# A change to a kernel

A Trainium2 kernel in raw Bass. Each change is traced through the code before it is run; then its result is given, and at the end why.

## The inputs

From the reference program:

~~~python
kernel_name = 'mk_adj_resnorm_d2_adj_r2_5c8205'
~~~

The reference program's inputs, by name, type and shape:

~~~text
x: float32 [2048, 256]
adj: int32 [2048, 2048]
nodemask: int32 [2048]
L0_gnn_h_target: float32 [2048, 256]
L0_gnn_ln1_scale: float32 [256]
L0_gnn_ln1_bias: float32 [256]
L0_gnn_Wq: float32 [256, 256]
L0_gnn_bq: float32 [256]
L0_gnn_Wk: float32 [256, 256]
L0_gnn_bk: float32 [256]
L0_gnn_Wv: float32 [256, 256]
L0_gnn_bv: float32 [256]
L0_gnn_Wo: float32 [256, 256]
L0_gnn_bo: float32 [256]
L0_gnn_ln2_scale: float32 [256]
L0_gnn_ln2_bias: float32 [256]
L0_gnn_W1: float32 [256, 1024]
L0_gnn_W2: float32 [1024, 256]
L1_gnn_W_w: float32 [256, 256]
L1_gnn_W_b: float32 [256]
L1_gnn_a: float32 [64, 1]
~~~

## The kernel

This version passes the check below. Parts that the changes do not touch are left out, as marked.

~~~python
import concourse.bass as bass
from concourse import mybir
from contextlib import ExitStack
P = 128
N = 2048
D = 256
H = 8
HD = D // H
NT = N // P
NC = D // P
FF = 4 * D
NF = FF // P
VW = HD + 1
PAIRS = NT // 2
NU = NT * NT
NV = NU + 6
NS = 2 * H
EPS = 1e-5
NEG = -1e30
EMPTY = -1e29
SLOPE = 0.2
# ... lines 22 to 28 stand in the diff
        def sb(name, shape, dt=f32):
            return ctx.enter_context(nc.sbuf_tensor(name, shape, dt))
        def pb(name, shape):
            return ctx.enter_context(nc.psum_tensor(name, shape, f32))
        def sem(name):
            return ctx.enter_context(nc.semaphore(name))
        xs = sb("xs", [P, NT, D])
        ht = sb("ht", [P, NT, D])
        krows = sb("krows", [P, NT, D])
        vrows = sb("vrows", [P, NT, H * VW])
        qT = sb("qT", [P, NT, NC, P])
        macc = sb("macc", [P, NT, H])
        vmean = sb("vmean", [P, D])
        k_dram = [nc.dram_tensor(f"k_dram{l}", (N, D), f32).ap() for l in range(2)]
        v_dram = [nc.dram_tensor(f"v_dram{l}", (N, H * VW), f32).ap() for l in range(2)]
# ... lines 44 to 59 left out
        s1c = sb("s1c", [P, NC])
        b1c = sb("b1c", [P, NC])
        bqc = sb("bqc", [P, NC])
        bhc = sb("bhc", [P, NC])
        nmi = sb("nmi", [P, NT], i32)
        tm = sb("tm", [P, NT])
        identf = sb("identf", [P, P])
        identb = sb("identb", [P, P], bf16)
        negi = sb("negi", [P, 4, P], bf16)
        onesm = sb("onesm", [P, P])
# ... lines 70 to 78 stand in the diff
        mrow = sb("mrow", [P, NU + 1], i32)
        invalid = sb("invalid", [P, NU + 1])
        tile4 = sb("tile4", [1, NU // 2 + 1, 4], i32)
        col4 = sb("col4", [1, NU // 2, 4], i32)
# ... lines 83 to 99 stand in the diff
        incl = sb("incl", [P, NT])
        tmp16 = sb("tmp16", [P, 2, NT])
        inclq = sb("inclq", [P, 3])
        t3 = sb("t3", [1, 1])
        xn = [sb(f"xn{r}", [P, 2, D]) for r in range(2)]
        hT = [sb(f"hT{r}", [P, 2, NC, P]) for r in range(2)]
        bhm = sb("bhm", [P, NC, P])
        ctx, group = ExitStack(), ctx
# ... lines 108 to 116 stand in the diff
        t0 = sb("t0", [1, NV])
        t1 = sb("t1", [1, NV])
        t2 = sb("t2", [1, NV])
        ctx.close()
# ... lines 121 to 123 left out
        Oacc = sb("Oacc", [P, NT, H * VW])
        ctx = ExitStack()
        urow = [sb(f"urow{r}", [P, 2], i32) for r in range(2)]
        vrow = [sb(f"vrow{r}", [P, 1], i32) for r in range(2)]
        uinv = [sb(f"uinv{r}", [P, 1]) for r in range(2)]
        Kg = [sb(f"Kg{r}", [P, D]) for r in range(2)]
        Vg = [sb(f"Vg{r}", [P, H * VW]) for r in range(2)]
        Mg = [sb(f"Mg{r}", [P, P], i32) for r in range(2)]
        Mb = [sb(f"Mb{r}", [P, P], bf16) for r in range(2)]
        qz = [sb(f"qz{r}", [P, H, P]) for r in range(2)]
        KTs = [sb(f"KTs{r}", [P, D]) for r in range(2)]
        Z = [sb(f"Z{r}", [P, H * P]) for r in range(2)]
        Y = sb("Y", [P, H * P])
        Pr = [sb(f"Pr{r}", [P, H * P]) for r in range(2)]
        PTs = [sb(f"PTs{r}", [P, H * P]) for r in range(2)]
        mu = sb("mu", [P, H])
        old = [sb(f"old{r}", [P, H]) for r in range(2)]
        dm = [sb(f"dm{r}", [P, H]) for r in range(2)]
        ea = [sb(f"ea{r}", [P, H]) for r in range(2)]
        ctx.close()
        ctx = ExitStack()
# ... lines 145 to 152 stand in the diff
        y = sb("y", [P, 2, D])
        yx = sb("yx", [P, 2, D])
        ctxT = sb("ctxT", [P, 2, NC, P])
        yT = sb("yT", [P, NC, 2, P])
# ... lines 157 to 162 left out
        pS = [pb(f"pS{r}", [P, H * P]) for r in range(2)]
        pPT = pb("pPT", [P, H * P])
        pKT = pb("pKT", [P, 512])
        pO = pb("pO", [P, 512])
        ld_x, ld_h, ld_w, ld_small = sem("ld_x"), sem("ld_h"), sem("ld_w"), sem("ld_small")
        ld_late = sem("ld_late")
        adj_ld = [sem(f"adj_ld{r}") for r in range(AR)]
        adj_used, consts, dconsts, waug = sem("adj_used"), sem("consts"), sem("dconsts"), sem("waug")
        ve_ready, rstd_ready = sem("ve_ready"), sem("rstd_ready")
        xn_ready, xn_used, ht_done = sem("xn_ready"), sem("xn_used"), sem("ht_done")
        tx_ready, hT_ready, hT_used = sem("tx_ready"), sem("hT_ready"), sem("hT_used")
        kvp_ready, kv_done = sem("kvp_ready"), sem("kv_done")
        qp_ready, q_done = sem("qp_ready"), sem("q_done")
        kv_stored = [sem("kv_stored0"), sem("kv_stored1")]
        any_ready, pos_ready, pay_ready = sem("any_ready"), sem("pos_ready"), sem("pay_ready")
        oh_ready, oh_used, idx_ready = sem("oh_ready"), sem("oh_used"), sem("idx_ready")
        done_ready, rows_ready = sem("done_ready"), sem("rows_ready")
# ... lines 180 to 183 left out
        S = []
        for l in range(2):
            S.append({n: sem(f"{n}_{l}") for n in (
                "k_got0", "k_got1", "v_got0", "v_got1", "m_got0", "m_got1", "q_got0", "q_got1",
                "listed", "vlisted", "mask_ready", "kt_ready", "kt_done", "s_ready", "s_free",
                "y_ready", "z_ready", "exp_done", "ea_done", "pt_ready", "pt_done",
                "pv_done", "merged", "q_clear")})
        M = [{n: sem(f"{n}_m{l}") for n in (
            "w8_ready", "ctx_ready", "ctxT_ready", "ctxT_done", "wo_ready", "ve_ready",
            "rstd_ready", "y_ready", "yT_ready", "yT_done", "h1_ready", "h1_done", "ff_ready",
# ... lines 194 to 199 left out
        def load4(engine, table, p, top):
            return nc.values_load_multi_w_load_instructions(
                table[0:1, ds(p, 1), :].rearrange("o p f -> o (p f)"), engines=[engine], min_val=0,
                max_val=top)[1]
        def wait_alone(e, semaphore, value):
            e.wait_ge(semaphore, value)
            e.sem_inc(carrier, 1)
        def heads(ap, w):
            return ap.rearrange("p (h w) -> p h w", w=w)
        def values(ap):
            return heads(ap, VW)[:, :, 0:HD]
        def store_rows(g, l, j, n):
            g.dma_start(k_dram[l].rearrange("(p a) w -> p a w", a=NT)[:, ds(j, n), :],
                        krows[:, ds(j, n), :]).then_inc(kv_stored[l], 16)
            g.dma_start(v_dram[l].rearrange("(p a) w -> p a w", a=NT)[:, ds(j, n), :],
                        vrows[:, ds(j, n), :]).then_inc(kv_stored[l], 16)
        def mean_part(j):
            return qT[:, ds(j, 1), :, :].rearrange("p o c t -> p (o c t)")
        SMALL = 16 * 15
        def sync_attention(sp, l):
            s = S[l]
            np_ = sp.value_load(npair[0:1, 0:1], min_val=1, max_val=NU // 2)
            def bring(u, r, j):
                sp.wait_ge(s["s_ready"], u + 1)
                for a in range(4):
                    rows = slice(HD * a, HD * a + HD)
                    sp.dma_start(qz[r][rows, a:H:4, :],
                                 qT[rows, ds(j, 1), :, :].rearrange("p o c t -> p (o c) t")
                                 ).then_inc(s[f"q_got{r}"], 16)
            sp.wait_ge(s["q_clear"], 1)
            tiles = load4(mybir.EngineType.SP, tile4, 0, NT - 1)
            bring(0, 0, tiles[2])
            bring(1, 1, tiles[3])
            with sp.Fori(0, np_) as p:
                tiles = load4(mybir.EngineType.SP, tile4, p + 1, NT - 1)
                bring(p * 2 + 2, 0, tiles[2])
                bring(p * 2 + 3, 1, tiles[3])
# ... lines 237 to 239 left out
        def _(sp):
            sp.dma_start(xs[:, :, :], x.rearrange("(p a) d -> p a d", a=NT)).then_inc(ld_x, 16)
            sp.dma_start(ht[:, :, :], h_target.rearrange("(p a) d -> p a d", a=NT)).then_inc(ld_h, 16)
# ... lines 243 to 245 left out
            with sp.Fori(1, NT // AR) as it:
                for r in range(AR):
                    sp.wait_ge(adj_used, it * AR + (r + 1 - AR))
                    sp.dma_start(adjb[r][:, :], adj_v[:, ds(it * AR + r, 1), :].rearrange(
# ... lines 250 to 253 left out
            with sp.Fori(0, PAIRS) as i:
# ... lines 255 to 260 left out
            with sp.Fori(0, PAIRS) as i:
# ... lines 262 to 265 left out
        def pool_attention(g, l):
            s = S[l]
            np_ = g.value_load(npair[0:1, 0:1], min_val=1, max_val=NU // 2)
            def sources(u, r, c):
                wait_alone(g, s["mask_ready"], u + 1)
                wait_alone(g, s["kt_ready"], u + 1)
                g.tensor_copy(urow[r][:, 0:1], srow[:, ds(c, 1)])
                g.tensor_copy(uinv[r][:, :], invalid[:, ds(c, 1)])
                g.tensor_copy(urow[r][:, 1:2], mrow[:, ds(c, 1)]).then_inc(s["listed"], 1)
                wait_alone(g, s["listed"], u + 1)
                g.indirect_dma_start(Mg[r][:, :], None, adj_s,
                                     bass.IndirectOffsetOnAxis(ap=urow[r][:, 1:2], axis=0)
                                     ).then_inc(s[f"m_got{r}"], 16)
                g.indirect_dma_start(Kg[r][:, :], None, k_dram[l],
                                     bass.IndirectOffsetOnAxis(ap=urow[r][:, 0:1], axis=0)
                                     ).then_inc(s[f"k_got{r}"], 16)
            def gather_values(r):
                g.indirect_dma_start(Vg[r][:, :], None, v_dram[l],
                                     bass.IndirectOffsetOnAxis(ap=vrow[r][:, 0:1], axis=0)
                                     ).then_inc(s[f"v_got{r}"], 16)
            def source_values(u, r, c):
                wait_alone(g, s["pv_done"], u + 1)
# ... lines 288 to 304 stand in the diff
            sources(3, 1, third)
            with g.Fori(0, np_) as p:
                columns = load4(mybir.EngineType.Pool, col4, p, NU)
                sources(p * 2 + 4, 0, columns[2])
                source_values(p * 2 + 1, 1, columns[0])
                sources(p * 2 + 5, 1, columns[3])
                source_values(p * 2 + 2, 0, columns[1])
# ... lines 312 to 317 left out
        def _(g):
            g.memset(identf[:, :], 0.0)
            g.memset(before[:, :], 1.0)
            g.memset(onesm[:, :], 1.0 / N)
# ... lines 322 to 337 stand in the diff
                            base=0, pattern=[[-1, P]], channel_multiplier=1)
# ... lines 339 to 346 stand in the diff
            g.drain()
            with g.Fori(0, NT // AR) as it:
                for k in range(AR):
                    j = it * AR + k
                    row = ht[:, ds(j, 1), :].rearrange("p o d -> p (o d)")
                    g.wait_ge(xn_ready, j + 1)
                    g.tensor_tensor(row, xn[k % 2][:, 1, :], s1bc[:, :], ALU.mult)
                    g.drain().then_inc(ht_done, 1)
                    g.tensor_tensor(row, row, bobc[:, :], ALU.add)
                wait_alone(g, kv_done, it * AR + (AR + 2))
                store_rows(g, 0, it * AR, AR)
# ... lines 358 to 362 left out
            def average(i):
                for k in range(2):
                    mine = Oacc[:, ds(i * 2 + k, 1), :].rearrange("p o w -> p (o w)")
                    g.tensor_tensor(heads(ctxr[:, k, :], HD), values(mine),
                                    w8[:, ds(i * 2 + k, 1), :].rearrange("p o h -> p (o h)")
                                    .unsqueeze(2).broadcast_to([P, H, HD]), ALU.mult)
                    g.tensor_tensor(heads(tmpr[:, k, :], HD), heads(vmean[:, :], HD),
                                    e8[:, ds(i * 2 + k, 1), :].rearrange("p o h -> p (o h)")
                                    .unsqueeze(2).broadcast_to([P, H, HD]), ALU.mult)
                g.drain()
                g.tensor_tensor(ctxr[:, :, :], ctxr[:, :, :], tmpr[:, :, :], ALU.add
                                ).then_inc(m["ctx_ready"], 1)
            def rsqrt(count):
                g.wait_ge(m["ve_ready"], count)
                g.tensor_tensor(rstd[:, 0:2], ve[:, 0:2], nhalf[:, 0:2], ALU.pow
                                ).then_inc(m["rstd_ready"], 1)
            def residual(i):
                g.wait_ge(m["y_ready"], i + 1)
                g.tensor_tensor(yx[:, :, :], y[:, :, :], xs[:, ds(i * 2, 2), :], ALU.add
# ... lines 382 to 388 left out
            g.memset(qrow[:, :, 1:D:HD], 1.0)
# ... lines 390 to 392 left out
            g.memset(krows[:, :, 0:D:HD], 1.0).then_inc(consts, 1)
            residual(0)
            rsqrt(2)
            with g.Fori(1, PAIRS - 1) as i:
# ... lines 397 to 408 left out
            with g.Fori(0, PAIRS) as i:
                for k in range(2):
                    last = g.tensor_tensor(heads(mean_part(i * 2 + k), HD), heads(vmean[:, :], HD),
# ... lines 412 to 414 left out
            with g.Fori(0, PAIRS) as i:
                pair = ds(i * 2, 2)
                wait_alone(g, m["ve_ready"], i + 1)
                g.tensor_tensor(rstd[:, pair], ve[:, pair], nhalf[:, 0:2], ALU.pow)
                g.drain()
                g.tensor_tensor(shift[:, pair], negmean[:, pair], rstd[:, pair], ALU.mult
                                ).then_inc(m["rstd_ready"], 1)
        def bcast(ap):
            return ap.partition_broadcast(P)
        def act_attention(act, l):
# ... lines 425 to 431 left out
            def keys(u, r):
                act.wait_ge(s["kt_ready"], u + 3)
                act.wait_ge(s["s_ready"], u + 1)
                act.activation(KTs[r][:, :], pKT[:, 0:D], ACT.Copy).then_inc(s["kt_done"], 1)
            def slope(u, r):
                act.wait_ge(s["s_ready"], u + 3)
                act.wait_ge(s["s_free"], u + 2)
                act.activation(Y[:, :], pS[r][:, :], ACT.Copy, scale=SLOPE).then_inc(s["y_ready"], 1)
            def weights(u, r):
                act.wait_ge(s["z_ready"], u + 3)
# ... lines 442 to 444 left out
            def transposed(u, r):
                act.wait_ge(s["pt_ready"], u + 3)
                act.wait_ge(s["pv_done"], u + 1)
                act.activation(PTs[r][:, :], pPT[:, :], ACT.Copy).then_inc(s["pt_done"], 1)
# ... lines 449 to 454 left out
            with act.Fori(0, np_) as p:
# ... lines 456 to 463 left out
        def _(act):
            def small(dst, src):
                act.dma_start(dst, src).then_inc(ld_small, 16)
            for c in range(NC):
                rows = slice(P * c, P * c + P)
# ... lines 469 to 471 left out
            small(s1c[:, :], ln1_sc)
            small(b1c[:, :], ln1_bc)
            small(bqc[:, :], bqc_d)
# ... lines 475 to 481 left out
            for q in range(4):
                small(acol[HD * q:HD * (q + 1), :], att_a)
# ... lines 484 to 488 left out
            act.dma_start(wwT[:, :, 0:D], WwT.rearrange("(c p) n -> p c n", p=P)).then_inc(ld_late, 16)
            act.dma_start(s2bc[:, :], bcast(ln2_s)).then_inc(ld_late, 16)
            act.dma_start(b2bc[:, :], bcast(ln2_b)).then_inc(ld_late, 16)
# ... lines 492 to 520 stand in the diff
            m = M[0]
            act.preload_act_table(ACT.Gelu_apprx_tanh)
            def turned(i, src, dst, ready, done):
                act.wait_ge(m[ready], i + 1)
                act.activation(dst, src, ACT.Copy).then_inc(m[done], 1)
            def turned_ctx(i):
                turned(i, pS[0][:, 0:512], ctxT[:, :, :, :].rearrange("p k c t -> p (k c t)"),
                       "ctxT_ready", "ctxT_done")
            def turned_y(i):
                turned(i, pS[1][:, 0:512], yT[:, :, :, :].rearrange("p c k t -> p (c k t)"),
                       "yT_ready", "yT_done")
            def turned_x1(i):
                act.wait_ge(m["x1_ready"], i + 1)
                act.activation(xs[:, ds(i * 2, 2), :], x1s[:, :, :], ACT.Copy)
                turned(i, pKT[:, :], x1T[:, :, :, :].rearrange("p k c t -> p (k c t)"),
                       "x1T_ready", "x1T_done")
            def turned_q(i):
                turned(i, pKT[:, :], qT[:, ds(i * 2, 2), :, :].rearrange("p k c t -> p (k c t)"),
                       "qrT_ready", "qT_done")
            def gelu(i):
                for f in range(NF // 2):
                    act.wait_ge(m["h1_ready"], i * (NF // 2) + (f + 1))
                    act.activation(h1[:, 2 * f:2 * f + 2, :].rearrange("p f t -> p (f t)"),
                                   (pS[1][:, 512:1024], pPT[:, 0:512])[f % 2],
# ... lines 545 to 551 left out
            with act.Fori(1, PAIRS - 1) as i:
# ... lines 553 to 566 left out
            def exponentials(i):
                e = vrows[:, ds(i * 2, 2), 0:D]
                wait_alone(act, m["c_ready"], i + 1)
                act.activation(e, krows[:, ds(i * 2, 2), :], ACT.Relu, scale=-1.0
                               ).then_inc(m["relu_done"], 1)
                wait_alone(act, m["relu_done"], i + 1)
                act.activation(e, e, ACT.Exp, scale=-1.0).then_inc(m["exp_ready"], 1)
            def normalised(i):
                wait_alone(act, m["rstd_ready"], i + 1)
                for k in range(2):
                    j = i * 2 + k
                    last = act.activation(krows[:, ds(j, 1), :], ht[:, ds(j, 1), :], ACT.Identity,
                                          bias=shift[:, ds(j, 1)], scale=rstd[:, ds(j, 1)])
                last.then_inc(m["out_ready"], 1)
            exponentials(0)
            with act.Fori(0, PAIRS - 1) as i:
                exponentials(i + 1)
                normalised(i)
            normalised(PAIRS - 1)
# ... lines 586 to 599 stand in the diff
                v.wait_ge(s[f"m_got{r}"], half * 16 + 16)
                v.wait_ge(s["s_ready"], u + 1)
                v.tensor_scalar(Mb[r][:, :], Mg[r][:, :], 0.0, uinv[r][:, 0:1], ALU.is_equal, ALU.max
                                ).then_inc(s["mask_ready"], 1)
            def leak(u, r):
                v.wait_ge(s["y_ready"], u + 1)
                v.wait_ge(s["exp_done"], u + 1)
                v.tensor_tensor(Z[r][:, :], pS[r][:, :], Y[:, :], ALU.max).then_inc(s["s_free"], 1)
            def add(u, j):
                mine = per_tile(Oacc, j)
                v.wait_ge(s["pv_done"], u + 3)
                v.tensor_tensor(mine, mine, pO[:, 0:H * VW], ALU.add).then_inc(s["merged"], 1)
            def rescale(u, r, j):
                mine = per_tile(Oacc, j)
                v.wait_ge(s["ea_done"], u + 2)
                v.tensor_tensor(heads(mine, VW), heads(mine, VW),
                                ea[r][:, :].unsqueeze(2).broadcast_to([P, H, VW]), ALU.mult)
            def step(u, r, tiles):
                scores = Z[r] if l else pS[r]
                v.wait_ge(s["s_free" if l else "s_ready"], u + 3)
                v.tensor_reduce(mu[:, :], heads(scores[:, :], P), AX.X, ALU.max)
                kept = per_tile(macc, tiles[2])
# ... lines 622 to 624 left out
                rescale(u - 2, r, tiles[0])
                v.drain()
                v.wait_ge(s["exp_done"], u + 1)
                v.tensor_tensor(dm[r][:, :], old[r][:, :], kept, ALU.subtract)
                v.tensor_tensor(heads(Z[r][:, :], P), heads(scores[:, :], P),
                                kept.unsqueeze(2).broadcast_to([P, H, P]), ALU.subtract
                                ).then_inc(s["z_ready"], 1)
                add(u - 2, tiles[0])
# ... lines 633 to 638 left out
            with v.Fori(0, np_) as p:
                tiles = load4(mybir.EngineType.DVE, tile4, p, NT - 1)
                for r in range(2):
                    mask(p * 2 + (r + 2), r, p + 1)
                    step(p * 2 + r, r, tiles[r:r + 3])
            tiles = load4(mybir.EngineType.DVE, tile4, np_, NT - 1)
            for r in range(2):
                v.drain()
                rescale(np_ * 2 + (r - 2), r, tiles[r])
                v.drain()
                add(np_ * 2 + (r - 2), tiles[r])
        def averaging_weights(v, ready):
            sums = Oacc[:, :, :].rearrange("p j (h w) -> p j h w", w=VW)[:, :, :, HD]
            v.tensor_scalar(e8[:, :, :], macc[:, :, :], EMPTY, None, ALU.is_lt)
            v.drain()
            v.tensor_tensor(l8[:, :, :], e8[:, :, :], sums, ALU.add)
            v.tensor_scalar(w8[:, :, :], e8[:, :, :], -1.0, 1.0, ALU.mult, ALU.add)
# ... lines 656 to 658 left out
            v.tensor_tensor(w8[:, :, :], w8[:, :, :], l8[:, :, :], ALU.mult).then_inc(ready, 1)
        def statistics(v, rows, ready):
            v.drain()
            for k in range(2):
                v.bn_stats(stats[:, k, :], rows[:, k, :])
# ... lines 664 to 667 left out
            v.tensor_scalar(ve[:, 0:2], mv[:, 0:2, 1], EPS, None, ALU.add).then_inc(ready, 1)
        def between(v):
            m = M[0]
            def norm2(i, count):
# ... lines 672 to 675 left out
                v.wait_ge(m["rstd_ready"], count)
# ... lines 677 to 688 left out
            def norm3(i, count):
# ... lines 690 to 694 left out
                v.wait_ge(m["rstd_ready"], count)
# ... lines 696 to 714 left out
            v.wait_ge(consts, 2)
# ... lines 716 to 724 left out
            v.tensor_copy(vmean[:, :], pS[0][:, 0:D])
        def ending(v):
            m = M[1]
            def average(i):
                for k in range(2):
                    j = ds(i * 2 + k, 1)
                    v.tensor_tensor(heads(krows[:, j, :].rearrange("p o d -> p (o d)"), HD),
                                    values(Oacc[:, j, :].rearrange("p o w -> p (o w)")),
                                    w8[:, j, :].rearrange("p o h -> p (o h)").unsqueeze(2)
                                    .broadcast_to([P, H, HD]), ALU.mult)
            def fill(i):
                pair = krows[:, ds(i * 2, 2), :].rearrange("p k d -> p (k d)")
                v.wait_ge(m["mean_ready"], i + 1)
                v.tensor_tensor(pair, pair, qT[:, ds(i * 2, 2), :, :].rearrange("p k c t -> p (k c t)"),
                                ALU.add).then_inc(m["c_ready"], 1)
            def positive(i):
                v.scalar_tensor_tensor(ht[:, ds(i * 2, 2), :], krows[:, ds(i * 2, 2), :], 0.0,
                                       xs[:, ds(i * 2, 2), :], ALU.max, ALU.add)
            def negative(i):
                v.wait_ge(m["exp_ready"], i + 1)
                v.scalar_tensor_tensor(ht[:, ds(i * 2, 2), :], vrows[:, ds(i * 2, 2), 0:D], -1.0,
                                       ht[:, ds(i * 2, 2), :], ALU.add, ALU.add)
            def moments(i):
                for k in range(2):
                    v.bn_stats(stats[:, k, :], ht[:, ds(i * 2 + k, 1), :].rearrange("p o d -> p (o d)"))
            def gather_moments():
                for k in range(2):
                    v.bn_aggr(mv[:, k, :], stats[:, k, :])
            def hand_over(i):
                v.tensor_scalar(negmean[:, ds(i * 2, 2)], mv[:, 0:2, 0], -1.0, None, ALU.mult)
                v.tensor_scalar(ve[:, ds(i * 2, 2)], mv[:, 0:2, 1], EPS, None, ALU.add
                                ).then_inc(m["ve_ready"], 1)
# ... lines 757 to 764 left out
            with v.Fori(0, PAIRS - 1) as i:
# ... lines 766 to 777 left out
            moments(PAIRS - 1)
            v.drain()
            gather_moments()
            v.drain()
# ... lines 782 to 801 stand in the diff
            v.wait_ge(consts, 1)
            v.tensor_copy(identb[:, :], identf[:, :])
            v.tensor_scalar(negi[:, :, :], identf[:, :].unsqueeze(1).broadcast_to([P, 4, P]), NEG,
                            None, ALU.mult)
            for c in range(NC):
                for q in range(4):
                    rows = slice(HD * q, HD * q + HD)
                    for i in range(2):
                        h = i * H + 4 * c + q
                        v.tensor_copy(ablk[rows, c, h:h + 1], acol[rows, i:i + 1])
# ... lines 812 to 828 stand in the diff
                                    adjb[k][:, :].rearrange("p (j a) -> p j a", a=P), AX.X, ALU.max,
                                    apply_absolute_value=True).then_inc(adj_used, 1)
                def keys_values(j, r):
                    v.wait_ge(kvp_ready, j + 1)
                    kvp = pPT[:, 512 * r:512 * r + 512]
                    v.scalar_tensor_tensor(krows[:, ds(j, 1), :].rearrange("p o d -> p (o d)"),
                                           kvp[:, 0:D], tm[:, ds(j, 1)], bkv[:, 0:D],
                                           ALU.mult, ALU.add)
                    v.scalar_tensor_tensor(values(vrows[:, ds(j, 1), :].rearrange("p o d -> p (o d)")),
                                           heads(kvp[:, D:2 * D], HD), tm[:, ds(j, 1)],
                                           heads(bkv[:, D:2 * D], HD),
                                           ALU.mult, ALU.add).then_inc(kv_done, 1)
# ... lines 841 to 853 stand in the diff
            v.drain()
            v.tensor_scalar(placei[:, :], place[:, :], float(P - 1), None, ALU.add)
            v.drain()
            v.tensor_scalar(loi[:, :], placei[:, :], P - 1, None, ALU.bitwise_and)
            v.tensor_scalar(placei[:, :], placei[:, :], 7, None, ALU.logical_shift_right)
            v.drain()
# ... lines 860 to 894 stand in the diff
            v.tensor_scalar(nbf[:, :], pS[1][:, 512:512 + NT], float(P - 1), None, ALU.add)
            v.drain()
            v.tensor_copy(nbi[:, :], nbf[:, :])
# ... lines 898 to 903 left out
            v.tensor_tensor_scan(incl[:, :], tmp16[:, 0, :], nbf[:, :], 0.0, ALU.mult, ALU.add)
            v.drain()
            v.tensor_tensor(tmp16[:, 0, :], incl[:, :], identf[:, 0:NT], ALU.mult)
            v.tensor_tensor(tmp16[:, 1, :], nbf[:, :], identf[:, 0:NT], ALU.mult)
            v.drain()
            v.tensor_reduce(inclq[:, 0:2], tmp16[:, :, :], AX.X, ALU.add)
            v.memset(inclq[:, 2:3], 1.0)
            v.drain()
            v.tensor_scalar(done[:, :], iou[0:NT, :], inclq[0:NT, 0:1], None, ALU.is_ge
                            ).then_inc(done_ready, 1)
            v.wait_ge(rows_ready, 1)
            tile_of, units_before = pKT[0:1, 0:NV], pO[0:1, 0:NV]
            v.scalar_tensor_tensor(t0[:, :], tile_of, float(NT), iou[0:1, :], ALU.mult, ALU.add)
            v.tensor_scalar(t1[:, :], iou[0:1, :], incl[0:1, NT - 1:NT], None, ALU.is_lt)
            v.tensor_scalar(t2[:, :], tile_of, float(NT - 1), None, ALU.min)
            v.drain()
            v.scalar_tensor_tensor(t0[:, :], t0[:, :], 1.0, units_before, ALU.add, ALU.subtract)
            v.memset(utile[:, 0:2], 0)
            v.tensor_copy(utile[:, 2:], t2[:, :])
            v.tensor_scalar(t3[:, :], incl[0:1, NT - 1:NT], 1.0, None, ALU.add)
            v.drain()
            v.tensor_tensor(ucol[:, :], t0[:, :], t1[:, :], ALU.mult)
            v.tensor_copy(npair[:, 1:2], t3[:, :])
            v.drain()
            v.tensor_copy(tile4[:, :, 0:2], utile[:, 0:NU + 2].rearrange("o (p f) -> o p f", f=2))
            v.tensor_copy(tile4[:, :, 2:4], utile[:, 2:NU + 4].rearrange("o (p f) -> o p f", f=2))
            v.tensor_copy(npair[:, 3:4], ucol[:, 0:1])
            v.tensor_copy(col4[:, :, 0:2], ucol[:, 1:NU + 1].rearrange("o (p f) -> o p f", f=2))
            v.tensor_copy(col4[:, :, 2:4], ucol[:, 4:NU + 4].rearrange("o (p f) -> o p f", f=2))
            v.tensor_scalar(npair[:, 2:3], npair[:, 1:2], 1, None, ALU.logical_shift_right)
            v.drain()
            v.tensor_scalar(npair[:, 0:1], npair[:, 2:3], 1.0, None, ALU.max)
            v.tensor_copy(npair[:, 1:2], ucol[:, 3:4])
            v.wait_ge(waug, 1)
            for c in range(NC):
                v.tensor_copy(wwT[:, c, D:D + NS], pPT[:, 512 + NS * c:512 + NS * (c + 1)])
            v.tensor_copy(bh[:, D:D + NS], pPT[:, 512 + 2 * NS:512 + 3 * NS])
            v.wait_ge(vm_ready, 1)
            v.tensor_copy(vmean[:, :], pS[0][:, 0:D])
# ... lines 943 to 950 left out
        def mean_values(pe):
            for j in range(NT):
                last = pe.matmul(heads(pS[0][:, 0:D], HD), onesm[:, :], values(vrows[:, j, :]),
                                 start=(j == 0), stop=(j == NT - 1))
            last.then_inc(vm_ready, 1)
        def tensor_attention(pe, l):
            s = S[l]
            np_ = pe.value_load(npair[0:1, 0:1], min_val=1, max_val=NU // 2)
# ... lines 959 to 969 left out
            def scores(u, r, half):
                pe.wait_ge(s["mask_ready"], u + 3)
                pe.wait_ge(s["s_free" if l else "z_ready"], u + 1)
# ... lines 973 to 1011 left out
        def dense(pe):
# ... lines 1013 to 1067 left out
            pe.wait_ge(m["ve_ready"], 1)
# ... lines 1069 to 1073 left out
            with pe.Fori(1, PAIRS - 1) as i:
# ... lines 1075 to 1090 left out
        def _(pe):
            pe.drain().then_inc(xn_used, 2)
            pe.drain().then_inc(hT_used, 2)
            pe.wait_ge(consts, 1)
            pe.wait_ge(ld_w, 16 * 6)
            with pe.Fori(0, NT // 2) as it:
                def turn(j, r):
                    pe.wait_ge(xn_ready, j + 1)
                    pe.wait_ge(hT_ready, j + 1)
                    for i in range(2):
                        for c in range(NC):
                            last = pe.transpose(pS[r][:, (2 * i + c) * P:(2 * i + c + 1) * P],
                                                xn[r][:, i, c * P:(c + 1) * P], identf[:, :])
                    last.then_inc(tx_ready, 1)
                    pe.drain().then_inc(xn_used, 1)
                def project(j, r):
                    pe.wait_ge(hT_ready, j + 3)
                    pe.wait_ge(kv_done, j + 1)
                    for c in range(NC):
                        last = pe.matmul(pPT[:, 512 * r:512 * r + 512], hT[r][:, 0, c, :],
                                         wkv[:, c, :], start=(c == 0), stop=(c == NC - 1))
                    last.then_inc(kvp_ready, 1)
                    pe.wait_ge(q_done, j + 1)
                    for f in range(NC):
                        for c in range(NC):
                            last = pe.matmul((pKT, pO)[r][:, f * P:(f + 1) * P],
                                             wq[:, c, f * P:(f + 1) * P], hT[r][:, 1, c, :],
                                             start=(c == 0), stop=(c == NC - 1))
                    last.then_inc(qp_ready, 1)
                    pe.drain().then_inc(hT_used, 1)
                for r in range(2):
                    turn(it * 2 + r, r)
                for r in range(2):
                    project(it * 2 + r, r)
            pe.wait_ge(any_ready, 1)
            pe.wait_ge(hT_ready, NT + 2)
            pe.wait_ge(q_done, NT + 2)
            pe.wait_ge(kv_done, NT + 2)
            pe.matmul(pS[0][:, 512:512 + NU], before[:, :], any16[:, :], start=True, stop=False,
                      skip_group_check=True)
            for i in range(NT - 1):
                mine = any16[:, NT * i:NT * (i + 1)]
                last = pe.matmul(pS[0][:, 512 + NT * (i + 1):512 + NU].rearrange("p (n j) -> p n j", j=NT),
                                 ones16[:, :], mine.unsqueeze(1).broadcast_to([P, NT - 1 - i, NT]),
                                 start=False, stop=(i == NT - 2), skip_group_check=True)
            for i in range(NT):
# ... lines 1137 to 1158 stand in the diff
                    pe.matmul(pPT[:, 512 + NS * c:512 + NS * (c + 1)], ww[:, o, c * P:(c + 1) * P],
                              ablk[:, o, :], start=(o == 0), stop=(o == NC - 1))
            for o in range(NC):
                last = pe.matmul(pPT[:, 512 + 2 * NS:512 + 3 * NS], bhm[:, o, :], ablk[:, o, :],
# ... lines 1163 to 1168 stand in the diff
            dense(pe)
            meet(pe, 3)
            tensor_attention(pe, 1)
            meet(pe, 4)
def kernel(x, adj, nodemask, L0_gnn_h_target, L0_gnn_ln1_scale, L0_gnn_ln1_bias, L0_gnn_Wq,
# ... lines 1174 to 1183 left out
    host = dict(x=x, h_target=L0_gnn_h_target, adj_s=adj_s, nodemask=nodemask,
# ... lines 1185 to 1190 left out
                att_a=by_chunk(L1_gnn_a, HD))
# ... lines 1192 to 1195 left out
    args["out"] = nc.dram_tensor("out_0", (N, D), mybir.dt.float32, kind="ExternalOutput").ap()
# ... lines 1197 to 1199 left out
~~~

## The check

Each version is built for the chip and then run in the instruction-level simulator with its race detector on. The run must end, and the outputs must be finite and agree with the reference within bounds. A version can fail by a data race, a semaphore race, a deadlock, NaN or inf, wrong values, a read of memory that it has not written, or a refusal by the build. The simulator fills memory that was never written with NaN and refuses most reads of bytes that still belong to an earlier tile. The race detector takes semaphore waits and drains, with what follows from them, as order. Queue order serves between TensorE's matmuls and transposes, except in the row-tile case below; on another engine it does not order a compute instruction's write after an earlier compute instruction's read, whatever the distance. It also counts as data races, when nothing orders them, two engines on one PSUM bank and 32-partition quadrant, reads included; two matmuls from different row tiles of one tiling mode into one bank and quadrant; and two Pool instructions in which different Q7 cores both read or both write the same 16 partitions, the cores being counted from each operand's start partition. A wait on an engine's compute instruction covers its earlier compute instructions. Most reads of SBUF or PSUM bytes last written under another tensor's name are refused, padding included.

## Change 1, to the kernel above

~~~diff
--- before.py
+++ after.py
@@ -22,7 +22,8 @@
 AR = 4
 def build(nc, ln1_sc, ln1_bc, bqc_d, Wbc, x, h_target, adj_s, nodemask, ln1_s, ln1_b, Wq, Wk, bk, Wv, bv, Wo, bo,
           ln2_s, ln2_b, W1, W2, Ww, WwT, Wb, att_a, out):
-    f32, bf16, i32 = mybir.dt.float32, mybir.dt.bfloat16, mybir.dt.int32
+    f32, i32 = mybir.dt.float32, mybir.dt.int32
+    bf16, f16 = mybir.dt.bfloat16, mybir.dt.float16
     ALU, ACT, AX = mybir.AluOpType, mybir.ActivationFunctionType, mybir.AxisListType
     ds = bass.ds
     with ExitStack() as ctx:
@@ -70,9 +71,7 @@
         ones16 = sb("ones16", [P, P], bf16)
         before = sb("before", [P, P], bf16)
         nhalf = sb("nhalf", [P, 2 * NT])
-        pvals = sb("pvals", [P, 1])
-        ioc = sb("ioc", [P, P], bf16)
-        iob = sb("iob", [P, NT], bf16)
+        ioc = sb("ioc", [P, P], f16)
         ioh = sb("ioh", [P, NU], bf16)
         iou = sb("iou", [P, NV])
         srow = sb("srow", [P, NU + 1], i32)
@@ -83,17 +82,20 @@
         npair = sb("npair", [1, 4], i32)
         stats = sb("stats", [P, 4, 6])
         mv = sb("mv", [P, 2 * NT, 2])
-        mv4 = sb("mv4", [P, 4, 2])
         ve = sb("ve", [P, 2 * NT])
         rstd = sb("rstd", [P, 2 * NT])
+        negmean = sb("negmean", [P, 2 * NT])
+        shift = sb("shift", [P, 2 * NT])
         ctx, whole = ExitStack(), ctx
+        xstats = sb("xstats", [P, 2 * NT, 6])
+        idp1 = sb("idp1", [P, NU])
         anyf = sb("anyf", [P, NU])
         any16 = sb("any16", [P, NU], bf16)
         place = sb("place", [P, NU])
         placei = sb("placei", [P, NU], i32)
         loi = sb("loi", [P, NU], i32)
         lof = sb("lof", [P, NU])
-        hif = sb("hif", [P, NU], bf16)
+        hif = sb("hif", [P, NU])
         srcf = sb("srcf", [P, NU])
         nbi = sb("nbi", [P, NT], i32)
         nbf = sb("nbf", [P, NT])
@@ -108,9 +110,10 @@
         adjb = [sb(f"adjb{r}", [P, N], i32) for r in range(AR)]
         ctx.close()
         ctx = ExitStack()
-        pay = sb("pay", [P, NU, 2, NT], bf16)
-        oneh = [sb(f"oneh{r}", [P, NT, P], bf16) for r in range(2)]
-        ab = sb("ab", [P, NT, 2, NT])
+        pay = sb("pay", [P, NU, NT], f16)
+        oneh = [sb(f"oneh{r}", [P, NT, P], f16) for r in range(2)]
+        slots = [sb(f"slots{r}", [P, NT]) for r in range(2)]
+        node1 = sb("node1", [P, NU])
         ucol = sb("ucol", [1, NV], i32)
         utile = sb("utile", [1, NV + 2], i32)
         done = sb("done", [NT, NV])
@@ -145,8 +148,6 @@
         e8 = sb("e8", [P, NT, H])
         w8 = sb("w8", [P, NT, H])
         l8 = sb("l8", [P, NT, H])
-        negmean = sb("negmean", [P, NT])
-        shift = sb("shift", [P, NT])
         ctxr = sb("ctxr", [P, 2, D])
         tmpr = sb("tmpr", [P, 2, D])
         z = sb("z", [P, 2, D])
@@ -288,17 +289,14 @@
                 g.tensor_copy(vrow[r][:, 0:1], srow[:, ds(c, 1)]).then_inc(s["vlisted"], 1)
                 wait_alone(g, s["vlisted"], u + 2)
                 gather_values(r)
-            for r in range(2):
-                last = g.memset(qz[r][:, :, :], 0.0)
-            last.then_inc(s["q_clear"], 1)
+            first = g.value_load(npair[0:1, 3:4], min_val=0, max_val=NU)
+            sources(0, 0, first)
+            columns = load4(mybir.EngineType.Pool, col4, 0, NU)
+            sources(1, 1, columns[0])
             g.memset(PTs[1][:, :], 0.0)
             g.memset(vrow[1][:, :], 0).then_inc(s["vlisted"], 1)
             wait_alone(g, s["vlisted"], 1)
             gather_values(1)
-            first = g.value_load(npair[0:1, 3:4], min_val=0, max_val=NU)
-            sources(0, 0, first)
-            columns = load4(mybir.EngineType.Pool, col4, 0, NU)
-            sources(1, 1, columns[0])
             source_values(0, 0, first)
             sources(2, 0, columns[1])
             third = g.value_load(npair[0:1, 1:2], min_val=0, max_val=NU)
@@ -322,16 +320,11 @@
             g.memset(ones16[:, :], 1.0)
             g.memset(nhalf[:, :], -0.5)
             g.memset(ablk[:, :, :], 0.0)
-            g.memset(vrows[:, :, :], 1.0)
             g.iota(ioc[:, :], [[1, P]], base=0, channel_multiplier=0,
-                   allow_small_or_imprecise_dtypes=True)
-            g.iota(iob[:, :], [[1, NT]], base=1, channel_multiplier=0,
                    allow_small_or_imprecise_dtypes=True)
             g.iota(ioh[:, :], [[1, NT], [0, NT]], base=0, channel_multiplier=0,
                    allow_small_or_imprecise_dtypes=True)
             g.iota(iou[:, :], [[1, NV]], base=0, channel_multiplier=0,
-                   allow_small_or_imprecise_dtypes=True)
-            g.iota(pvals[:, :], [[0, 1]], base=1, channel_multiplier=1,
                    allow_small_or_imprecise_dtypes=True)
             g.drain()
             g.affine_select(out=identf[:, :], in_=identf[:, :], compare_op=ALU.not_equal, fill=1.0,
@@ -339,8 +332,16 @@
             g.affine_select(out=before[:, :], in_=before[:, :], compare_op=ALU.is_ge, fill=0.0,
                             base=-1, pattern=[[1, P]], channel_multiplier=-1)
             g.drain().then_inc(consts, 1)
-            g.wait_ge(ve_ready, 1)
-            g.tensor_tensor(rstd[:, :], ve[:, :], nhalf[:, :], ALU.pow).then_inc(rstd_ready, 1)
+            for i in range(2):
+                mine = slice(NT * i, NT * (i + 1))
+                g.wait_ge(ve_ready, i + 1)
+                g.tensor_tensor(rstd[:, mine], ve[:, mine], nhalf[:, 0:NT], ALU.pow)
+                g.drain()
+                g.tensor_tensor(shift[:, mine], negmean[:, mine], rstd[:, mine], ALU.mult
+                                ).then_inc(rstd_ready, 1)
+            g.memset(vrows[:, :, HD:H * VW:VW], 1.0)
+            g.iota(idp1[:, :], [[1, NT], [0, NT]], base=1, channel_multiplier=NT,
+                   allow_small_or_imprecise_dtypes=True).then_inc(consts, 1)
             g.wait_ge(ld_small, SMALL)
             g.drain().then_inc(ht_done, 2)
             g.tensor_tensor(bobc[:, :], bobc[:, :], b1bc[:, :], ALU.add)
@@ -492,29 +493,46 @@
             act.drain().then_inc(hT_ready, 2)
             act.drain().then_inc(q_done, 2)
             act.preload_act_table(ACT.Identity)
-            act.wait_ge(dconsts, 1)
-            with act.Fori(0, NT // 2) as it:
-                def scale(j, r):
-                    act.wait_ge(tx_ready, j + 1)
-                    act.wait_ge(hT_used, j + 1)
-                    for i in range(2):
-                        for c in range(NC):
-                            last = act.activation(
-                                hT[r][:, i, c, :], pS[r][:, (2 * i + c) * P:(2 * i + c + 1) * P],
-                                ACT.Identity, bias=b1c[:, c:c + 1], scale=s1c[:, c:c + 1])
-                    last.then_inc(hT_ready, 1)
-                def queries(j, r):
-                    act.wait_ge(qp_ready, j + 1)
+            def normalise(j, r):
+                wait_alone(act, xn_used, j + 1)
+                wait_alone(act, ht_done, j + 1)
+                for i, src in enumerate((xs, ht)):
+                    last = act.activation(xn[r][:, i, :], src[:, ds(j, 1), :].rearrange("p o d -> p (o d)"),
+                                          ACT.Identity, bias=shift[:, ds(j + i * NT, 1)],
+                                          scale=rstd[:, ds(j + i * NT, 1)])
+                last.then_inc(xn_ready, 1)
+            def scale(j, r):
+                act.wait_ge(tx_ready, j + 1)
+                act.wait_ge(hT_used, j + 1)
+                for i in range(2):
                     for c in range(NC):
                         last = act.activation(
-                            qT[:, ds(j, 1), c, :].rearrange("p o t -> p (o t)"),
-                            (pKT, pO)[r][:, c * P:(c + 1) * P],
-                            ACT.Identity, bias=bqc[:, c:c + 1], scale=float(HD) ** -0.5)
-                    last.then_inc(q_done, 1)
+                            hT[r][:, i, c, :], pS[r][:, (2 * i + c) * P:(2 * i + c + 1) * P],
+                            ACT.Identity, bias=b1c[:, c:c + 1], scale=s1c[:, c:c + 1])
+                last.then_inc(hT_ready, 1)
+            def queries(j, r):
+                act.wait_ge(qp_ready, j + 1)
+                for c in range(NC):
+                    last = act.activation(
+                        qT[:, ds(j, 1), c, :].rearrange("p o t -> p (o t)"),
+                        (pKT, pO)[r][:, c * P:(c + 1) * P],
+                        ACT.Identity, bias=bqc[:, c:c + 1], scale=float(HD) ** -0.5)
+                last.then_inc(q_done, 1)
+            act.wait_ge(rstd_ready, 2)
+            for r in range(2):
+                normalise(r, r)
+            act.wait_ge(ld_small, SMALL)
+            act.wait_ge(dconsts, 1)
+            with act.Fori(0, NT // 2 - 1) as it:
                 for r in range(2):
                     scale(it * 2 + r, r)
+                    normalise(it * 2 + (r + 2), r)
                 for r in range(2):
                     queries(it * 2 + r, r)
+            for r in range(2):
+                scale(NT - 2 + r, r)
+            for r in range(2):
+                queries(NT - 2 + r, r)
             meet(act, 1)
             act_attention(act, 0)
             meet(act, 2)
@@ -586,14 +604,18 @@
         def vector_attention(v, l):
             s = S[l]
             np_ = v.value_load(npair[0:1, 0:1], min_val=1, max_val=NU // 2)
+            v.drain().then_inc(s["mask_ready"], 2)
+            v.drain().then_inc(s["s_free"], 2)
+            v.drain().then_inc(s["z_ready"], 2)
+            for r in range(2):
+                last = v.memset(qz[r][:, :, :], 0.0)
+            last.then_inc(s["q_clear"], 1)
             v.memset(macc[:, :, :], NEG)
             v.memset(Oacc[:, :, :], 0.0)
             for r in range(2):
                 v.memset(ea[r][:, :], 1.0)
             v.memset(pO[:, 0:H * VW], 0.0)
-            v.drain().then_inc(s["mask_ready"], 2)
-            v.drain().then_inc(s["s_free"], 2)
-            v.drain().then_inc(s["z_ready"], 2)
+            v.drain()
             def per_tile(a, j):
                 return a[:, ds(j, 1), :].rearrange("p o w -> p (o w)")
             def mask(u, r, half):
@@ -782,20 +804,17 @@
             hand_over(PAIRS - 1)
         @block.vector
         def _(v):
-            v.wait_ge(ld_x, 16)
-            v.wait_ge(ld_h, 16)
-            with v.Fori(0, NT // 2) as it:
-                for k in range(2):
-                    for i, src in enumerate((xs, ht)):
-                        v.bn_stats(stats[:, 2 * k + i, :],
-                                   src[:, ds(it * 2 + k, 1), :].rearrange("p o d -> p (o d)"))
+            for i, (src, loaded) in enumerate(((xs, ld_x), (ht, ld_h))):
+                v.wait_ge(loaded, 16)
+                for j in range(NT):
+                    v.bn_stats(xstats[:, NT * i + j, :], src[:, j, :])
                 v.drain()
-                for k in range(4):
-                    v.bn_aggr(mv4[:, k, :], stats[:, k, :])
+                for j in range(NT):
+                    v.bn_aggr(mv[:, NT * i + j, :], xstats[:, NT * i + j, :])
                 v.drain()
-                v.tensor_copy(mv[:, ds(it * 4, 4), :], mv4[:, :, :])
-            v.drain()
-            v.tensor_scalar(ve[:, :], mv[:, :, 1], EPS, None, ALU.add).then_inc(ve_ready, 1)
+                mine = slice(NT * i, NT * (i + 1))
+                v.tensor_scalar(negmean[:, mine], mv[:, mine, 0], -1.0, None, ALU.mult)
+                v.tensor_scalar(ve[:, mine], mv[:, mine, 1], EPS, None, ALU.add).then_inc(ve_ready, 1)
             v.wait_ge(ld_small, SMALL)
             v.tensor_scalar(tm[:, :], nmi[:, :], 1.0, None, ALU.is_equal)
             v.tensor_scalar(bqc[:, :], bqc[:, :], float(HD) ** -0.5, None, ALU.mult)
@@ -812,17 +831,7 @@
             v.tensor_copy(bhm[:, :, :], bhc[:, :].unsqueeze(2).broadcast_to([P, NC, P]))
             v.drain().then_inc(dconsts, 1)
             v.drain().then_inc(kv_done, 2)
-            v.wait_ge(rstd_ready, 1)
             with v.Fori(0, NT // AR) as it:
-                def normalise(j, r):
-                    v.wait_ge(xn_used, j + 1)
-                    v.wait_ge(ht_done, j + 1)
-                    for i, src in enumerate((xs, ht)):
-                        last = v.tensor_scalar(
-                            xn[r][:, i, :], src[:, ds(j, 1), :].rearrange("p o d -> p (o d)"),
-                            mv[:, ds(j * 2 + i, 1), 0:1].rearrange("p o d -> p (o d)"),
-                            rstd[:, ds(j * 2 + i, 1)], ALU.subtract, ALU.mult)
-                    last.then_inc(xn_ready, 1)
                 def edges(j, k):
                     v.wait_ge(adj_ld[k], it * 16 + 16)
                     v.tensor_reduce(anyf[:, ds(j * NT, NT)],
@@ -841,13 +850,12 @@
                 for half in range(AR // 2):
                     pair = [(it * AR + (2 * half + r), r) for r in range(2)]
                     for j, r in pair:
-                        normalise(j, r)
-                    for j, r in pair:
                         edges(j, 2 * half + r)
                     for j, r in pair:
                         keys_values(j, r)
             v.drain()
             v.tensor_scalar(any16[:, :], anyf[:, :], 0.0, None, ALU.is_gt).then_inc(any_ready, 1)
+            v.wait_ge(consts, 2)
             v.wait_ge(pos_ready, 1)
             v.scalar_tensor_tensor(place[:, :], pS[0][:, 512:512 + NU], 1.0, any16[:, :],
                                    ALU.add, ALU.mult)
@@ -860,35 +868,29 @@
             v.tensor_copy(lof[:, :], loi[:, :])
             v.tensor_copy(hif[:, :], placei[:, :])
             v.drain()
-            v.tensor_tensor(pay[:, :, 1, :], hif[:, :].unsqueeze(2).broadcast_to([P, NU, NT]),
-                            iob[:, :].unsqueeze(1).broadcast_to([P, NU, NT]), ALU.is_equal)
-            v.drain()
-            v.tensor_scalar(pay[:, :, 0, :], pay[:, :, 1, :], pvals[:, 0:1], None, ALU.mult)
-            v.drain()
-            v.tensor_tensor(pay[:, :, 1, :], pay[:, :, 1, :],
-                            ioh[:, :].unsqueeze(2).broadcast_to([P, NU, NT]), ALU.mult)
-            v.drain().then_inc(pay_ready, 1)
+            for b in range(NT):
+                last = v.scalar_tensor_tensor(pay[:, :, b], hif[:, :], float(b + 1), idp1[:, :],
+                                              ALU.is_equal, ALU.mult)
+            last.then_inc(pay_ready, 1)
             with v.Fori(0, NT // 2) as it:
                 for r in range(2):
-                    j = it * 2 + r
-                    v.wait_ge(oh_used, j + 1)
+                    v.tensor_copy(slots[r][:, :], lof[:, ds(it * 2 + r, NT, step=NT)])
+                v.drain()
+                for r in range(2):
+                    v.wait_ge(oh_used, it * 2 + (r + 1))
                     for i in range(NT):
-                        last = v.tensor_scalar(oneh[r][:, i, :], ioc[:, :], lof[:, ds(j + i * NT, 1)],
+                        last = v.tensor_scalar(oneh[r][:, i, :], ioc[:, :], slots[r][:, i:i + 1],
                                                None, ALU.is_equal)
                     last.then_inc(oh_ready, 1)
+                v.drain()
             v.wait_ge(idx_ready, 1)
-            v.tensor_copy(ab[:, :, :, :].rearrange("p j w b -> p (j w b)"), pPT[:, 0:512])
+            v.tensor_copy(node1[:, :], pPT[:, 0:NU])
             v.memset(srow[:, 0:1], 0)
             v.memset(mrow[:, 0:1], 0)
             v.memset(invalid[:, 0:1], 1.0)
             v.drain()
-            tiles = srcf[:, :].rearrange("p (j b) -> p j b", b=NT)
-            v.scalar_tensor_tensor(tiles, ab[:, :, 0, :], float(NT), ab[:, :, 1, :],
-                                   ALU.mult, ALU.add)
-            v.tensor_scalar(invalid[:, 1:].rearrange("p (j b) -> p j b", b=NT), ab[:, :, 0, :], 0.0,
-                            None, ALU.is_equal)
-            v.drain()
-            v.tensor_scalar(srcf[:, :], srcf[:, :], float(-NT), 0.0, ALU.add, ALU.max)
+            v.tensor_scalar(invalid[:, 1:], node1[:, :], 0.0, None, ALU.is_equal)
+            v.tensor_scalar(srcf[:, :], node1[:, :], -1.0, 0.0, ALU.add, ALU.max)
             v.drain()
             v.tensor_copy(srow[:, 1:], srcf[:, :])
             v.scalar_tensor_tensor(mrow[:, 1:], srcf[:, :], float(NT), ioh[:, :], ALU.mult, ALU.add)
@@ -1137,22 +1139,6 @@
                 last = pe.matmul(pS[1][:, 512:512 + NT], ones16[:, :], any16[:, NT * i:NT * (i + 1)],
                                  start=(i == 0), stop=(i == NT - 1))
             last.then_inc(pos_ready, 1)
-            pe.drain().then_inc(oh_used, 2)
-            pe.wait_ge(pay_ready, 1)
-            with pe.Fori(0, NT // 2) as it:
-                for r in range(2):
-                    j = it * 2 + r
-                    pe.wait_ge(oh_ready, j + 1)
-                    for i in range(NT):
-                        last = pe.matmul(pPT[:, ds(j * 2 * NT, 2 * NT)], oneh[r][:, i, :],
-                                         pay[:, ds(j + i * NT, 1), :, :].rearrange("p o w b -> p (o w b)"),
-                                         start=(i == 0), stop=(i == NT - 1))
-                    pe.drain().then_inc(oh_used, 1)
-            pe.drain().then_inc(idx_ready, 1)
-            pe.wait_ge(done_ready, 1)
-            pe.matmul(pKT[0:1, 0:NV], inclq[0:NT, 2:3], done[:, :], start=True, stop=True)
-            pe.matmul(pO[0:1, 0:NV], inclq[0:NT, 1:2], done[:, :], start=True, stop=True
-                      ).then_inc(rows_ready, 1)
             pe.wait_ge(ld_late, 16 * 7)
             for c in range(NC):
                 for o in range(NC):
@@ -1163,6 +1149,22 @@
                                  start=(o == 0), stop=(o == NC - 1))
             last.then_inc(waug, 1)
             mean_values(pe)
+            pe.drain().then_inc(oh_used, 2)
+            pe.wait_ge(pay_ready, 1)
+            with pe.Fori(0, NT // 2) as it:
+                for r in range(2):
+                    j = it * 2 + r
+                    pe.wait_ge(oh_ready, j + 1)
+                    for i in range(NT):
+                        last = pe.matmul(pPT[:, ds(j * NT, NT)], oneh[r][:, i, :],
+                                         pay[:, ds(j + i * NT, 1), :].rearrange("p o b -> p (o b)"),
+                                         start=(i == 0), stop=(i == NT - 1))
+                    pe.drain().then_inc(oh_used, 1)
+            pe.drain().then_inc(idx_ready, 1)
+            pe.wait_ge(done_ready, 1)
+            pe.matmul(pKT[0:1, 0:NV], inclq[0:NT, 2:3], done[:, :], start=True, stop=True)
+            pe.matmul(pO[0:1, 0:NV], inclq[0:NT, 1:2], done[:, :], start=True, stop=True
+                      ).then_inc(rows_ready, 1)
             meet(pe, 1)
             tensor_attention(pe, 0)
             meet(pe, 2)
~~~

### Trace

1. Hunks in order.
- Dtypes: `f16` is added. `pvals`, `iob`, `mv4` go, and `ioc` becomes f16.
- SBUF: `negmean` and `shift` move outward at [P, 32]; `xstats`, `idp1`, `slots`, `node1` are new; `hif` becomes f32; `pay` becomes [P, 256, 16] f16; `ab` goes.
- Pool attention: the `qz` memsets leave, and `sources(0)` and `sources(1)` precede the `PTs[1]`/`vrow[1]` memsets.
- Pool start: the full `vrows` memset becomes a strided one, `rstd` and `shift` come in two halves, and `idp1` adds a second `consts` increment.
- ACT: `normalise` arrives from the Vector engine.
- Vector attention: three initial increments move to the front, `qz` memsets are added, and a drain closes the setup.
- Vector start: batched statistics, new `pay`, `slots` and `node1` arithmetic.
- PE: the `waug` matmuls and `mean_values` precede the one-hot loop.

2. Statistics. For i=0 the Vector engine waits `ld_x`, writes `xstats` rows 0..15, drains, aggregates into `mv` 0..15, drains, then writes `negmean` and `ve` with `ve_ready` 1. For i=1 it uses rows 16..31. `mv` changes from 2j+i to 16i+j; does the reader follow? ACT uses `ds(j + i * NT, 1)` for both operands. Pool waits 1 then 2, and drains between `pow` and the product that reads `rstd`. ACT waits `rstd_ready` 2, the last product. rstd*x − mean*rstd is the old result.

3. ACT never waits `ld_x` or `ld_h`. The vector waits on both precede `ve_ready` 1 and 2, which precede `rstd_ready` 2, so the loads are ordered. `s1c` and `b1c` are read only in `scale`, after `wait_ge(ld_small, SMALL)` and `dconsts`.

4. Does the ACT loop hang? Start values are `xn_used` 2, `ht_done` 2, `hT_ready` 2, `hT_used` 2.
- Prologue: `normalise` 0 and 1 need 1 and 2.
- it=0: `scale(0)` needs `tx_ready` 1; `normalise(2)` needs `xn_used` 3 (after turn 0) and `ht_done` 3 (Pool row 0, waiting on `xn_ready` 1). `scale(1)` and `normalise(3)` are alike. PE `project(0)` needs `hT_ready` 3, from `scale(0)`.
- it=1: `normalise(4)` and `(5)` need `ht_done` 5 and 6, from Pool rows 2 and 3, which precede Pool's wait for `kv_done` 6.
- it=2: `normalise(6)` needs `ht_done` 7, so Pool must pass `kv_done` 6, that is keys 0..3. `project(3)` needs `scale(3)`, issued in it=1. There is no cycle.
- it=6: `normalise` 14 and 15 are the last; `scale` and `queries` 14 and 15 follow the loop.

The xn buffer is rewritten only after both PE and Pool readers have signalled.

5. `vrows`: the whole fill has become columns 32, 65, ..., 263. The other 256 are written by `keys_values` through `values`, so every stored byte is written. Pool drains before its store loop. Can a vector write meet the memset unordered? `ht_done` comes from a Pool drain after the memset, ACT waits for it before tile 0, and keys follow from that; the columns are disjoint as well.

6. `consts` reaches 2 at `idp1`, but `between` still has `v.wait_ge(consts, 2)`, which formerly waited for `g.memset(krows[:, :, 0:D:HD], 1.0).then_inc(consts, 1)`. That wait no longer holds anything. Does a vector access to `krows` or `qrow` then race the Pool fill? In the printed Pool order, `residual(0)` and `rsqrt(2)` follow the krows fill. The second norm waits `m["rstd_ready"]`; if its first count is 2, that increment is from `rsqrt(2)`, and a wait on an engine's compute instruction covers its earlier compute instructions. Layer-1 keys derived from that norm's result would come after it. The lines using `krows` and `qrow` there are left out, so no unordered access can be named. The `consts` increments all come from Pool in order, so no wait is met by rival increments.

7. `idp1` = 1 + 16p + i, at most 1+16·127+15 = 2048, exact in f16. `ioc` goes to 127. `hif` equal to b+1 matches the old base-1 `iob`. Old source: 16(p+1)+i−16; new: node1−1 = 16p+i. Empty slots give 0, hence `invalid` 1 and source 0, as before. `v.wait_ge(consts, 2)` closes the Pool write of `idp1`.

8. One-hot loop. `slots[r]` takes columns j, j+16, ..., j+240; for j=15 the last is 255, inside 256. How the builder bounds a stepped dynamic slice is not printed. A drain stands after the copies and another at the loop's end, closing read-after-write and rewrite. `oh_used` starts at 2; writing `oneh` for j needs j+1, that is PE finished j−2. Output columns 16j..16j+15 stay in bank 0 of `pPT`, each group closing before the next starts. Both operands are f16.

9. The earlier PE block writes `pPT` columns 512 up and `pS[0]` 0..255. Vector reads of `pPT` are past by `kv_done` 18, ACT reads of `pS[0]` by `hT_ready` 18. The concurrent vector read of place is `pS[0]` 512..767, another bank: 512 fp32 fill one 2 KiB bank, as the Trainium skill's PSUM page says. The final vector reads wait `waug` and `vm_ready`.

10. Attention start. `mask_ready` 2, `s_free` 2, `z_ready` 2 now precede the `pO` and `Oacc` memsets. Can PE reach `pO` early? `scores(0)` needs `mask_ready` 3, raised by `mask(0)` after the new drain. The unit −1 product has its waits left out; `merged` rises only in `add`, after that drain, and `add(-2)` is what consumes the zeroed `pO`. Nothing printed shows a premature write. `qz`: SP waits `q_clear` before its DMA, and the increment is on the second memset, covering the first.

11. Pool reordering: `sources` 0 and 1 need `mask_ready` and `kt_ready` 1 and 2. The first is given at once; ACT's `kt_ready` u+3 implies an initial 2. `PTs[1]` is still cleared before the `vlisted` wait that precedes the gather for V. No wait turns on Pool's later progress.

12. Space: outer growth is 256 bytes less small removals; the group gains about 2.3 KiB while `pay` and `ab` shrink by 10 KiB. The total cannot be formed.

13. No failure follows from the printed lines. The riskiest new access is the Pool `krows` fill against the vector's layer-1 keys once `consts` 2 is spent; `rsqrt(2)`, queued after it and awaited through `m["rstd_ready"]`, is the line expected to close it. The forecast is a pass, with the left-out lines of `between` the main doubt.

Verdict before the run: it passes the check (chance of passing: 73 in 100).

### Result

The version passed the check.

## Why change 1 passed

A near version failed with a data race:

~~~text
RaceCondition: Single-core race (core 0)
WRITE(slots0) without proper synchronization with prior op READ(slots0) which is DVE instruction #163, but this WRITE is only synchronized with DVE instructions through #162.
Prior Instruction I-2312 : DVE TensorScalarPtr wait:S[oh_used]>=R[DVE_tmp_2304] out=[dt.float16@oneh0_set:[[2048, 128], [1, 128]]] in=[dt.float16@ioc_set:[[128, 128], [1, 128]], dt.float32@slots0_set:[[16, 128], [1, 1]]] op0=AluOpType.is_equal reverse0=False op1=AluOpType.bypass reverse1=False apply_transpose=False is_tensor_scalar_addr=False is_scalar_tensor_tensor=False is_tensor_tensor_scan=False negate_second_output=False 
[cut]
~~~

From that version to this one:

~~~diff
--- before.py
+++ after.py
@@ -883,4 +883,5 @@
                                                None, ALU.is_equal)
                     last.then_inc(oh_ready, 1)
+                v.drain()
             v.wait_ge(idx_ready, 1)
             v.tensor_copy(node1[:, :], pPT[:, 0:NU])
~~~

The easiest place to break is the reuse of `slots[r]`. The earlier kernel read `lof[:, ds(j + i * NT, 1)]` directly and never rewrote it inside the loop. Now each trip copies 16 columns into `slots0` and `slots1`, and 16 `tensor_scalar` instructions read each buffer. The next trip's `v.tensor_copy(slots[r][:, :], ...)` overwrites them on the same engine.

The drain after the copies orders copy before reads. Only the second `v.drain()`, at the end of the loop body, orders the reads before the next trip's copies. The near version lacks exactly that line. Its message names a `WRITE(slots0)` against DVE #163, an `is_equal` reading `slots0` and writing `oneh0`, with the write ordered only through #162. The writer is the next trip's `slots[0]` copy, since no other line writes that buffer, and the mid-trip drain falls before #163.

The `oh_used` waits cannot stand in. They come after the copies, and in trip 0 they need only 1 and 2, which PE's initial increment of 2 already supplies.

The deciding rule is the check's statement that queue order outside TensorE does not order a compute instruction's write after an earlier compute instruction's read; the message confirms it. The Trainium skill's VectorE page warns of same-engine read-after-write, not of this order. A chip was not run.

The trace in hindsight. The forecast was right. Step 8 decided it: it names both drains as closing "read-after-write and rewrite", which is the line the near version lacks. Step 13 ranked the `krows` fill as riskiest, while the near run failed at `slots0`.

Recounted: columns 32 to 263 of `vrows`, `ht_done` 7 for `normalise(6)`, node maximum 2048, and 10 KiB saved by `pay` and `ab` all hold.

Step 6 rested on left-out lines of `between` and an assumed `rsqrt(2)` count. Step 10 rested on left-out waits of the unit −1 product, step 11 on an inferred initial `kt_ready`, and step 8 left stepped-slice bounds open. The pass settles these for the simulator only.

To carry over. When a loop gains a scratch buffer that one engine fills and then reads, look for one ordering from fill to reads and a second from the reads to the next trip's fill, placed before that fill.
